# A change to a kernel

A Trainium2 kernel in raw Bass. Each change is traced through the code before it is run; then its result is given, and at the end why.

## The inputs

The reference program's inputs, by name, type and shape:

~~~text
x: float32 [8, 128, 128]
ctx_768: float32 [8, 128, 96]
mask_BxS_bf1: bool [8, 128]
mask_BxS2_bf1: bool [8, 128]
mask_BxS2_bk0: bool [8, 128]
L0_attn_Wq: float32 [128, 1024]
L0_attn_Wk: float32 [128, 1024]
L0_attn_Wv: float32 [128, 1024]
L0_attn_Wo: float32 [1024, 128]
L0_xattn_Wq: float32 [128, 512]
L0_xattn_Wk: float32 [96, 512]
L0_xattn_Wv: float32 [96, 512]
L0_xattn_Wout: float32 [512, 128]
L0_xattn_bout: float32 [128]
L0_ffn_router_w: float32 [8, 128]
L0_ffn_w1: float32 [8, 128, 512]
L0_ffn_b1: float32 [8, 512]
L0_ffn_w2: float32 [8, 512, 128]
L0_ffn_b2: float32 [8, 128]
L1_attn_Wq: float32 [16, 128, 64]
L1_attn_Wk: float32 [16, 128, 64]
L1_attn_Wv: float32 [16, 128, 64]
L1_attn_proj_w: float32 [128, 1024]
L1_attn_proj_b: float32 [128]
L1_xattn_Wq: float32 [128, 128]
L1_xattn_Wk: float32 [96, 128]
L1_xattn_Wv: float32 [96, 128]
L1_xattn_W_film_in: float32 [128, 256]
L1_xattn_b_film_in: float32 [256]
L1_xattn_W_film_out: float32 [128, 256]
L1_xattn_b_film_out: float32 [256]
L1_xattn_g_norm_in: float32 [128]
L1_xattn_b_norm_in: float32 [128]
L1_xattn_g_norm_out: float32 [128]
L1_xattn_b_norm_out: float32 [128]
L1_xattn_g_ffn: float32 [128]
L1_xattn_b_ffn: float32 [128]
L1_xattn_W1: float32 [128, 512]
L1_xattn_b1: float32 [512]
L1_xattn_W2: float32 [512, 128]
L1_xattn_b2: float32 [128]
L1_xattn_log_dt: float32 [128]
L1_xattn_A_re: float32 [128, 64]
L1_xattn_A_im: float32 [128, 64]
L1_xattn_C_re: float32 [128, 64]
L1_xattn_C_im: float32 [128, 64]
L1_xattn_D_skip: float32 [128]
L1_xattn_mod_gate: float32 []
L1_ffn_wqkv: float32 [2, 128, 1536]
L1_ffn_q_scale: float32 [2, 64]
L1_ffn_k_scale: float32 [2, 64]
L1_ffn_wo: float32 [2, 512, 128]
L1_ffn_ln_g: float32 [2, 128]
L1_ffn_ln_b: float32 [2, 128]
L1_ffn_w1: float32 [2, 128, 682]
L1_ffn_b1: float32 [2, 682]
L1_ffn_w2: float32 [2, 341, 128]
L1_ffn_b2: float32 [2, 128]
L2_attn_Wq: float32 [128, 128]
L2_attn_bq: float32 [128]
L2_attn_Wk: float32 [128, 128]
L2_attn_bk: float32 [128]
L2_attn_Wv: float32 [128, 128]
L2_attn_bv: float32 [128]
L2_attn_Wo: float32 [128, 128]
L2_attn_bo: float32 [128]
L2_attn_rel_k_emb: float32 [257, 8]
L2_attn_rel_v_emb: float32 [257, 8]
L2_xattn_Wq: float32 [128, 128]
L2_xattn_Wk: float32 [96, 128]
L2_xattn_Wv: float32 [96, 128]
L2_xattn_Wo: float32 [128, 128]
L2_ffn_gate_w: float32 [128, 8]
L2_ffn_w1: float32 [8, 128, 512]
L2_ffn_w2: float32 [8, 512, 128]
L3_attn_Wq_down: float32 [128, 1024]
L3_attn_Wk_down: float32 [128, 1024]
L3_attn_Wv_down: float32 [128, 1024]
L3_attn_Wq_up_c: float32 [64, 4]
L3_attn_Wq_up_e: float32 [64, 4]
L3_attn_Wk_up_c: float32 [64, 4]
L3_attn_Wk_up_e: float32 [64, 4]
L3_attn_Wv_up: float32 [64, 8]
L3_attn_Wc: float32 [128, 128]
L3_xattn_ln_x_g: float32 [96]
L3_xattn_ln_x_b: float32 [96]
L3_xattn_ln_l_g: float32 [128]
L3_xattn_ln_l_b: float32 [128]
L3_xattn_qn_g: float32 [64]
L3_xattn_kn_g: float32 [64]
L3_xattn_Wq: float32 [128, 128]
L3_xattn_Wkv: float32 [256, 96]
L3_xattn_Wlkv: float32 [256, 128]
L3_xattn_Wo: float32 [128, 128]
L3_xattn_bo: float32 [128]
L3_ffn_w_g: float32 [128, 8]
L3_ffn_c_fc: float32 [8, 128, 512]
L3_ffn_c_proj: float32 [8, 512, 128]
~~~

## The kernel

This version passes the check below. Parts that the changes do not touch are left out, as marked.

~~~python
import itertools
from contextlib import ExitStack
import numpy as np
import concourse.bass as bass
from concourse import mybir
LAYERS = (0, 1, 2, 3, 4, 5, 6, 7, 8, 9, 10, 11)
ALU = mybir.AluOpType
ACT = mybir.ActivationFunctionType
F32 = mybir.dt.float32
BF16 = mybir.dt.bfloat16
AX_X = mybir.AxisListType.X
ds = bass.ds
P = 128
B = 8
PAIRS = B // 2
D = 128
CTX = 96
BANK = 512
# ... lines 19 to 21 left out
    def __init__(self, sem, names, base=0):
        self.sem, self.names, self.now, self.base = sem, list(names), 0, base
# ... lines 24 to 27 left out
    def turn(self):
        return len(self.names)
# ... lines 30 to 42 left out
    def at(self, name, it=0):
        place = self.names.index(name)
        if isinstance(it, int) and it == self.last_turn:
            place -= sum(n in self.left_out for n in self.names[:place])
        return (it + 1) * len(self.names) + (self.base + place + 1)
# ... lines 48 to 53 left out
    def sbuf(self, name, shape, dt=F32):
        return self.ctx.enter_context(self.nc.sbuf_tensor(name, shape, dt))
    def sem(self, name):
        return self.ctx.enter_context(self.nc.semaphore(name))
    def marks(self, name, names):
        return Marks(self.sem(name), names)
    def count(self, name):
        if name not in self.counts:
            self.counts[name] = Count(self.sem(name))
        self.counts[name].base = self.counts[name].raised
        return self.counts[name]
    def loop_marks(self, name, names, loops):
        count = self.count(name)
# ... lines 67 to 77 left out
        for _ in range(n):
# ... lines 79 to 81 left out
        for _ in range(n):
# ... lines 83 to 93 left out
        self.tensor, self.at = tensor, 0
    def take(self, *shape):
        n = int(np.prod(shape))
        ap = self.tensor[:, self.at:self.at + n]
        self.at += n
        assert self.at <= self.tensor.shape[1], self.at
        if len(shape) == 2:
            ap = ap.rearrange("p (a b) -> p a b", a=shape[0])
        if len(shape) == 3:
            ap = ap.rearrange("p (a b c) -> p a b c", a=shape[0], b=shape[1])
        return ap
def for_heads(bias, n=4):
    return bias.unsqueeze(1).broadcast_to([bias.shape[0], n, bias.shape[1]])
def layer_l0_xattn(core, tag, w):
    nc, ps, norm = core.nc, core.ps, NormInBlock(core, ready=2)
    next_norm = NormInBlock(core, earlier=norm)
    H, K = 8, 64
    CH = H * K // P
# ... lines 112 to 121 left out
    rows = lambda n: slice(K * n, K * n + K)
    half = lambda h: slice(h * BANK, h * BANK + BANK)
    (ones_set, x_out, biased, filled, emptied, scores, tops, shifted, turned, exped, valued, inverse, normed, added) = (
        core.count(n) for n in (
            "ones_set", "x_out", "x_biased", "bank_filled", "bank_emptied", "attn_scores", "attn_tops", "attn_shifted",
            "attn_turned", "attn_exped", "attn_valued", "attn_inverse", "attn_normed", "attn_added"))
    TURNS = range(-1, B + 2)
    first = [("k", 0, 0), ("q", 0, 0), ("q", 0, 1)] + [("k", 0, i) for i in range(1, CH)]
# ... lines 130 to 133 left out
    order = list(first)
# ... lines 135 to 238 left out
            def empty(kind, n, *m):
                src = bank((kind, n, *m))
                m = m[0] if m else 0
                if kind == "k":
                    a = nc.scalar.copy(kT[:, m, half(n)], src[:, :])
                elif kind == "v":
                    a = nc.scalar.copy(vaug[:, n, :, 0:K], src[:, :].rearrange("p (h k) -> p h k", k=K))
                else:
                    a = nc.scalar.mul(qT[:, n % 2, 2 * m:2 * m + 2, :], src[:, :].rearrange("p (i t) -> p i t", i=2), K ** -0.5)
                a.then_inc(emptied.sem, emptied.up())
# ... lines 249 to 306 left out
        self.sem, self.raised, self.base = sem, 0, 0
    def up(self, by=1):
        self.raised += by
        return by
    def at(self, n, by=1):
        return self.base + (n + 1) * by
class NormInBlock:
    EVENTS = ("stats", "aggr", "eps", "rstd", "xn", "turned")
    def __init__(self, core, src=None, out=None, earlier=None, ready=0):
        self.core, self.nc, self.ready = core, core.nc, ready
        self.src, self.out = core.x if src is None else src, core.xn if out is None else out
        self.counts = [core.count(f"norm_{n}") for n in self.EVENTS] if earlier is None else earlier.counts
        self.stats, self.aggr, self.eps, self.rstd, self.xn, self.turned = self.counts
# ... lines 320 to 331 left out
        nc, core, half = self.nc, self.core, B // 2
# ... lines 333 to 342 left out
        core, half = self.core, B // 2
# ... lines 344 to 356 left out
        core, half = self.core, B // 2
# ... lines 358 to 360 left out
        rows = slice(half * h, half * h + half)
# ... lines 362 to 373 left out
    def __init__(self, core, c, wo, more=None, o=None):
        self.core, self.nc, self.wo = core, core.nc, wo
# ... lines 376 to 531 left out
    nc, ps, norm = core.nc, core.ps, NormInBlock(core, ready=1)
    ahead = NormInBlock(core, earlier=norm)
# ... lines 534 to 538 left out
        core.count(n) for n in ("ones_set", "keys_made", "values_made", "keys_out", "keys_read",
                                                "keys_out1", "values_out", "x_out", "queries_made", "queries_out"))
    keys_dve = core.count("moved")
    half = lambda h: slice(h * BANK, h * BANK + BANK)
    made = lambda bank: ps[bank][:, :].rearrange("p (b h d) -> p b h d", b=4, h=16)
# ... lines 544 to 633 left out
    nc, ps, norm = core.nc, core.ps, NormInBlock(core, ready=1)
    ahead = NormTwice(core, core.xn, earlier=norm)
# ... lines 636 to 643 left out
    (ones_set, eff_made, eff_out, x_out, made, rotated, k_summed, q_summed, keys_out, values_made, values_out) = (
        core.count(n) for n in ("ones_set", "eff_made", "eff_out", "x_out", "made", "rotated",
                                                "k_summed", "q_summed", "keys_out", "values_made", "values_out"))
# ... lines 647 to 792 left out
class Route:
    BANK_OF_SCORES = 7
    def __init__(self, core, tag, c, w):
        self.core, self.nc, self.tag = core, core.nc, tag
        self.wr, self.tri = w.take(8), w.take(P)
        self.gates, self.val, self.prob = c.take(8, B), c.take(B, 8), c.take(B, 8)
        self.spare, self.top, self.col, self.total = c.take(B, 16), c.take(B, 8), c.take(B), c.take(B)
        self.picks, self.before = [c.take(B, 8) for _ in range(2)], [c.take(B, 8) for _ in range(2)]
# ... lines 801 to 803 left out
        at = 64 * n
# ... lines 805 to 807 left out
    def pe(self, pe):
        for b in range(B):
            mm = self.nc.tensor.matmul(self.scores()[:, b * 8:(b + 1) * 8], self.core.xnT[:, b * P:(b + 1) * P], self.wr,
                                       start=True, stop=True)
        mm.then_inc(self.scored.sem, self.scored.up())
# ... lines 813 to 825 left out
        link = Link(dve, self.chain)
# ... lines 827 to 835 left out
        nc.vector.tensor_tensor(self.gates.rearrange("p e b -> p b e"), pick, over_experts(self.total), ALU.mult) \
            .then_inc(self.done.sem, self.done.up())
# ... lines 838 to 850 stand in the diff
        zeros = c.take(6 * (B + 4), 8)
        self.lows, self.zeros = lows, zeros
        self.sums = [[zeros[:, (B + 4) * (3 * k + i):(B + 4) * (3 * k + i + 1), :] for i in range(3)] for k in range(2)]
        self.picks = [self.sums[k][0][:, 4:, :] for k in range(2)]
        self.left, self.kept = [c.take(B, 16) for _ in range(2)], [c.take(B, 8) for _ in range(2)]
        self.spots, self.row, self.given = c.take(2 * B, n), c.take(2 * B), c.take(2 * B)
        self.cleared, self.placed, self.sourced = (core.count(f"route_{n}") for n in ("cleared", "chosen", "gates"))
    def of(self, k):
        return slice(B * k, B * k + B)
    def pool(self, pool):
        self.nc.gpsimd.memset(self.lows, self.LOW).then_inc(self.cleared.sem, self.cleared.up())
        self.nc.gpsimd.memset(self.zeros, 0.0).then_inc(self.cleared.sem, self.cleared.up())
    def pe_counts(self, pe, k):
# ... lines 864 to 866 left out
        mm = nc.tensor.matmul(counts, ones, self.before[k].rearrange("p b e -> p (b e)"), start=False, stop=(k == 0))
        if k == 1:
            mm = nc.tensor.matmul(self.by_batch(counts), ones, self.before[0][:, B - 1:B, :].broadcast_to([P, B, 8]),
                                  start=False, stop=True)
        mm.then_inc(self.counted.sem, self.counted.up())
    def dve_pick(self, link, k, values):
        nc, src = self.nc, self.values if k == 0 else self.left[0]
        one, two, four = self.sums[k]
# ... lines 875 to 883 left out
    def dve_place(self, dve, link, k):
# ... lines 885 to 887 left out
        link(nc.vector.scalar_tensor_tensor(out=kept, in0=counts, scalar=self.CAP + 0.5, in1=self.picks[k],
                                            op0=ALU.is_lt, op1=ALU.mult))
# ... lines 890 to 893 left out
        nc.vector.tensor_copy(self.core.places[:, mine], self.row[:, mine]).then_inc(self.placed.sem, self.placed.up())
    def dve(self, dve):
        nc, val, prob, kept = self.nc, self.val, self.prob, self.kept
        scores = self.by_batch(self.scores())
        link = self.link = Link(dve, self.chain)
# ... lines 899 to 912 left out
        link(nc.vector.reciprocal(self.total, self.total))
        link(nc.vector.tensor_tensor(prob, prob, over_experts(self.total), ALU.mult))
# ... lines 915 to 923 stand in the diff
        nc.vector.tensor_reduce(self.given, self.spots, AX_X, ALU.add).then_inc(self.sourced.sem, self.sourced.up())
def expert_beside(buffer, width, e):
    at = width + 2 * BANK * e
    return buffer[:, at:at + BANK], buffer[:, at + BANK:at + 2 * BANK]
def mixture(core, tag, c, buffer, w1, w2, act_func, route, aside=None):
    nc, ps, x, norm = core.nc, core.ps, core.x, NormInBlock(core, ready=2)
    other = None if aside is None else NormInBlock(core, aside, aside, earlier=norm)
    ahead = NormInBlock(core, earlier=norm if other is None else other)
    E, HC = 8, 4
    UNITS, COUNTS_AT, ASIDE_AT = 2 * E, 2, 4
    UP_BANKS, Y_BANKS = (0, 1, 2, 3), (4, 5, 6)
    beside = [expert_beside(buffer, core.width[tag], e) for e in range(2)]
    wa, wb = [a for a, _ in beside], [b.rearrange("p (c d) -> p c d", c=HC) for _, b in beside]
    hT = [c.take(HC, BANK) for _ in range(2)]
    half = lambda h: slice(h * BANK, h * BANK + BANK)
    x_out, up_made, up_out, down_made, added = (core.count(n) for n in (
        "x_out", "expert_up", "expert_act", "expert_down", "expert_added"))
    loads = [core.count(f"expert_weights{s}") for s in range(2)]
    with nc.Block(tag, no_gpsimd_drain=True) as block:
        @block.sync
        def _(sp):
            for e in range(2, E):
                sp.wait_ge(down_made.sem, down_made.at(2 * (e - 2) + 1))
                load = loads[e % 2]
                sp.dma_start(wa[e % 2], w1[e]).then_inc(load.sem, load.up(16))
                sp.dma_start(wb[e % 2].rearrange("p c d -> p (c d)"), w2[e]).then_inc(load.sem, load.up(16))
        @block.gpsimd
        def _(pool):
            for h in range(2):
                norm.pool(pool, h)
            if other is not None:
                pool.wait_ge(norm.xn.sem, norm.batch(norm.xn, B - 1))
# ... lines 956 to 959 left out
        def _(pe):
            def up(u):
                e, h = u // 2, u % 2
                if h == 0 and e < 2:
                    pe.wait_ge(core.expert_ahead[e], 32 * (EXPERTS_AHEAD.index(tag) + 1))
                elif h == 0:
                    pe.wait_ge(loads[e % 2].sem, loads[e % 2].at(e // 2 - 1, 32))
                for i in range(HC):
                    if u > 0:
                        pe.wait_ge(up_out.sem, up_out.at((u - 1) * HC + i))
                    nc.tensor.matmul(ps[UP_BANKS[i]][:, :], wa[e % 2][:, i * P:(i + 1) * P], core.xnT[:, half(h)],
                                     start=True, stop=True).then_inc(up_made.sem, up_made.up())
            def down(u):
# ... lines 973 to 976 left out
                for t in range(4):
                    for i in range(HC):
                        mm = nc.tensor.matmul(ps[Y_BANKS[u % 3]][:, t * P:(t + 1) * P], hT[h][:, i, t * P:(t + 1) * P],
# ... lines 980 to 1035 left out
def pe_logits(core, pe, tag, wr, done):
    pe.wait_ge(*core.w_loaded[tag])
    for b in range(B):
        mm = core.nc.tensor.matmul(core.ps[0][:, b * 8:(b + 1) * 8], core.xnT[:, b * P:(b + 1) * P], wr,
                                   start=True, stop=True)
    mm.then_inc(done.sem, done.up())
# ... lines 1042 to 1065 left out
def layer_l2_ffn(core, tag, w, w1, w2):
    c = Carve(core.scratch)
# ... lines 1068 to 1101 stand in the diff
            for first, last in ((2, 5), (5, 8)):
                to, rest = slice(first - 2, last - 2), slice(first, last)
# ... lines 1104 to 1145 stand in the diff
                e, h = jobs[j]
                if e < 2:
                    pe.wait_ge(core.expert_ahead[e], 32 * (EXPERTS_AHEAD.index(tag) + 1))
                else:
                    pe.wait_ge(load.sem, load.at(0, 64))
                tokens = takenT[:, (e - FIRST) * CAP:(e - FIRST) * CAP + CAP] if h is None else core.xnT[:, half(h)]
                for i in chunks:
                    if j > 0:
                        pe.wait_ge(up_out.sem, up_out.at((j - 1) * HC + i))
                    nc.tensor.matmul(ps[UP_BANKS[i]][:, 0:N(j)], wa[e][:, i * P:(i + 1) * P], tokens,
                                     start=True, stop=True).then_inc(up_made.sem, up_made.up())
            def down(j):
                e, h = jobs[j]
# ... lines 1159 to 1168 stand in the diff
                pe.wait_ge(fetched[g].sem, fetched[g].at(0, 16))
                if g == 0:
                    pe.wait_ge(route.done.sem, route.done.at(0))
# ... lines 1172 to 1180 stand in the diff
            up(0, range(2))
            norm.pe(pe, 1, Y_BANKS[1])
            up(0, range(2, HC))
            pe.wait_ge(*core.w_loaded[tag])
            pe.wait_ge(x_out.sem, x_out.at(1))
            route.pe(pe)
# ... lines 1187 to 1191 left out
            down(A - 1)
            turn(0)
            turn(1)
            for j in range(A, len(jobs) + 1):
                if j < Z:
# ... lines 1197 to 1204 stand in the diff
        def _(act):
            act.wait_ge(norm.turned.sem, norm.half(norm.turned, 0))
            nc.scalar.copy(core.xnT[:, half(0)], ps[Y_BANKS[0]][:, :]).then_inc(x_out.sem, x_out.up())
            core.load_table(ACT.Gelu)
            def empty(g):
                act.wait_ge(filled.sem, filled.at(g))
                n = (groups[g].stop - groups[g].start) * P
                nc.scalar.copy(takenT[:, 4 * P * g:4 * P * g + n], ps[TURN_BANKS[g]][:, 0:n]) \
                    .then_inc(emptied.sem, emptied.up())
            for j in range(len(jobs)):
                if j == 1:
                    core.load_table(ACT.Exp)
                    route.act(act)
                    core.load_table(ACT.Gelu)
# ... lines 1219 to 1226 stand in the diff
                    act.wait_ge(up_made.sem, up_made.at(j * HC + i))
                    nc.scalar.activation(hT[j % 2][:, i, 0:N(j)], ps[UP_BANKS[i]][:, 0:N(j)], ACT.Gelu) \
                        .then_inc(up_out.sem, up_out.up())
        @block.vector
        def _(dve):
            def add(j):
                e, h = jobs[j]
# ... lines 1234 to 1289 stand in the diff
    CAP = int(P * 2.0 / E) + 1
    N = B * CAP
    PARTS = ((0, 3), (3, 6), (6, 8))
    c = Carve(core.scratch)
    wr, b1, b2, tri, order = w.take(E), w.take(E, HC), w.take(E), w.take(P), w.take(CAP)
    placed, scored = w.take(B, E, CAP), w.take(B, E, CAP)
    given = [w.take(B, P)[0:CAP * (last - first)] for first, last in PARTS]
    wa, wb = c.take(E, HC * P), c.take(E, HC, D)
    taken, yT = c.take(E, B, CAP), c.take(B, E, CAP)
    hT = [c.take(HC, N) for _ in range(2)]
# ... lines 1300 to 1302 left out
    UP_BANKS, DOWN_BANKS, TURN_BANK, OUT_BANKS = (0, 1, 2), (3, 4), 5, (6, 7)
    half = lambda h: slice(h * BANK, h * BANK + BANK)
    flat = lambda ap: ap.rearrange("p a b -> p (a b)")
    (chain, logits_done, shifted, exp_done, ready, turned, chosen, back, masked, counted, x_out, found,
     weighed, gathered, copied, up, gelu, down, down_out, filled, emptied, spread, added) = (
        core.count(n) for n in (
            "route_chain", "route_logits", "route_shifted", "route_exp", "route_by_token", "route_by_expert",
            "route_chosen", "route_gates", "route_picks", "route_counts", "x_out", "attn_tops",
            "attn_shifted", "attn_scores", "qk_out", "attn_projected", "attn_exped", "attn_valued", "attn_outs",
            "bank_filled", "bank_emptied", "attn_turned", "attn_added"))
    weights_loaded = [core.count(f"expert_weights{n}") for n in range(2)]
    turns = [("given", k, h) for k in range(3) for h in range(2)] + [("out", k, h) for k in range(3) for h in range(2)]
    at = {1: {0: turns[0], 1: turns[1]}, 2: {0: turns[2], 1: turns[3]}, 3: {0: turns[4], 1: turns[5]},
          5: {0: turns[6], 1: turns[7]}, 7: {0: turns[8], 1: turns[9]}, 9: {0: turns[10], 1: turns[11]}}
    spread_at = {6: 0, 8: 1, 10: 2}
    with nc.Block(tag, no_gpsimd_drain=True) as block:
        @block.sync
        def _(sp):
            for n in range(2):
                four, load = slice(4 * n, 4 * n + 4), weights_loaded[n]
                sp.dma_start(wa[:, four, :], w1[four].rearrange("e p f -> p e f")).then_inc(load.sem, load.up(16))
                sp.dma_start(wb[:, four].rearrange("p e c d -> p e (c d)"), w2[four].rearrange("e p f -> p e f")) \
                    .then_inc(load.sem, load.up(16))
# ... lines 1326 to 1332 left out
        def _(pe):
# ... lines 1334 to 1363 left out
            def turn(task):
                kind, k, h = task
                f = next(fills)
                if f > 0:
                    pe.wait_ge(emptied.sem, emptied.at(f - 1))
                first, last = PARTS[k]
                if kind == "given":
                    pe.wait_ge(weighed.sem, weighed.at(2 * h + 1))
                else:
                    pe.wait_ge(down_out.sem, down_out.at(last - 1))
                for i in range(4):
                    src = (scored if kind == "given" else yT)[:, 4 * h + i, first:last, :].rearrange("p e c -> p (e c)")
                    t = nc.tensor.transpose(ps[TURN_BANK][0:CAP * (last - first), i * P:(i + 1) * P], src,
                                            core.ident[:, :])
                t.then_inc(filled.sem, filled.up())
# ... lines 1379 to 1462 left out
            def empty(task):
                kind, k, h = task
                f = next(fills)
                dve.wait_ge(filled.sem, filled.at(f))
                if kind == "out" and k > 0:
                    dve.wait_ge(spread.sem, spread.at(2 * (k - 1) + 1))
                rows = slice(0, CAP * (PARTS[k][1] - PARTS[k][0]))
                dst = given[k] if kind == "given" else y[rows]
                nc.vector.tensor_copy(flat(dst[:, 4 * h:4 * h + 4, :]), ps[TURN_BANK][rows, :]) \
                    .then_inc(emptied.sem, emptied.up())
# ... lines 1473 to 1486 left out
def layer_l0_attn(core, tag, w):
    nc, ps, norm = core.nc, core.ps, NormInBlock(core)
    ahead = NormInBlock(core, earlier=norm)
    CH, K = 8, 64
# ... lines 1491 to 1493 left out
    ek, ekT, us, gg, mm = c.take(CH, P), c.take(CH * P), c.take(CH * P), c.take(CH, D), c.take(D)
# ... lines 1495 to 1500 left out
     sums_act, heads_made, inverse, scaled, joined, joined_out, projected, added) = (
        core.count(n) for n in (
            "x_out", "keys_out1", "keys_out", "keys_made", "attn_tops", "attn_exped", "attn_turned", "qk_out",
            "exped_left", "queries_made", "queries_out", "attn_shifted", "attn_scores", "attn_inverse", "attn_normed",
            "attn_valued", "attn_outs", "attn_projected", "attn_added"))
# ... lines 1506 to 1657 left out
def layer_l1_attn(core, tag, w):
    nc, ps, norm = core.nc, core.ps, NormInBlock(core)
    ahead = NormInBlock(core, earlier=norm)
# ... lines 1661 to 1673 left out
    tokens = lambda ap: ap.rearrange("p (b t) -> p b t", b=2)
    rows = lambda n: slice(K * n, K * n + K)
    half = lambda h: slice(h * BANK, h * BANK + BANK)
    (x_out, filled, emptied, emptied_dve, stored, loaded0, loaded1, scores, tops, exped, inverse, scaled, turned,
     copied, valued, outs, added) = (
        core.count(n) for n in (
            "x_out", "bank_filled", "bank_emptied", "attn_back", "v_stored", "v_loaded0", "v_loaded1",
            "attn_scores", "attn_tops", "attn_exped", "attn_inverse", "attn_normed", "attn_turned",
            "attn_shifted", "attn_valued", "attn_outs", "attn_added"))
# ... lines 1683 to 1703 left out
    with nc.Block(tag, no_gpsimd_drain=True) as block:
# ... lines 1705 to 1831 left out
            def empty(u, m):
                src = bank("in", u, m)
                if m < 4:
                    b = 2 * u + m // 2
                    if b >= 2:
                        act.wait_ge(stored.sem, stored.at(b - 2, 16))
                    a = nc.scalar.copy(vtok[:, b % 2, m % 2 * BANK:m % 2 * BANK + BANK], src[:, :])
                else:
                    a = nc.scalar.mul(*placed(u, m, src))
                a.then_inc(emptied.sem, emptied.up())
# ... lines 1842 to 1877 left out
        def _(dve):
# ... lines 1879 to 1883 left out
            for n in TURNS:
# ... lines 1885 to 1902 left out
                for u, m in projections(n):
                    if by_dve(("in", u, m)):
# ... lines 1905 to 1907 left out
                        if m < 4:
                            b = 2 * u + m // 2
                            if b >= 2:
                                dve.wait_ge(stored.sem, stored.at(b - 2, 16))
# ... lines 1912 to 1941 left out
def layer_l3_xattn(core, tag, w):
# ... lines 1943 to 1953 left out
    shift, prob = c.take(2, BANK), c.take(8, P).rearrange("p (h n) t -> p h n t", h=2)
    ss, rn, power = c.take(2 * B), c.take(2 * B), c.take(2 * B)
# ... lines 1956 to 1962 stand in the diff
    rows = lambda h: slice(K * h, K * h + K)
    flat = lambda ap: ap.rearrange("p a b -> p (a b)")
# ... lines 1965 to 1977 left out
    with nc.Block(tag, no_gpsimd_drain=True) as block:
        @block.gpsimd
        def _(pool):
# ... lines 1981 to 1987 left out
            pool.wait_ge(*core.w_loaded[tag])
# ... lines 1989 to 1998 left out
        def _(pe):
# ... lines 2000 to 2004 left out
            pe.wait_ge(*core.w_loaded[tag])
# ... lines 2006 to 2470 left out
def layer_l1_ffn(core, tag, w):
    nc, ps = core.nc, core.ps
    DEPTH, HID, H, K, HF = 2, 341, 8, 64, D // 2
    WIDTHS = [P, P, HID - 2 * P]
    CHUNKS = len(WIDTHS)
# ... lines 2476 to 2478 left out
    GATED_BANKS, DOWN_BANK = (((0, 1), (2, 3), (0, 1)), ((2, 3), (6, 7), (2, 3))), (5, 1)
# ... lines 2480 to 2672 left out
            def up(d, h, i):
                n, m = chunk_at(d, h, i), WIDTHS[i]
                if n >= 2:
                    pe.wait_ge(gated.sem, gated.at(n - 2))
                pe.wait_ge(taken.sem, taken.at(hand_at(d, (5, 8)[h])))
                for part in range(2):
                    mm = nc.tensor.matmul(ps[GATED_BANKS[h][i][part]][0:m, :],
                                          w1[d][:, part * HID + i * P:part * HID + i * P + m], xn2T[:, half(h)],
                                          start=True, stop=True)
                mm.then_inc(up_made.sem, up_made.up())
# ... lines 2683 to 2762 left out
            def take(d, n, bank):
                act.wait_ge(handed.sem, handed.at(hand_at(d, n)))
                if n > 0:
                    a = nc.scalar.activation(xn2T[:, (n - 1) * P:n * P], ps[bank][:, HF:HF + P], ACT.Identity,
                                             bias=lb[d], scale=lg[d])
                if n < B:
                    a = nc.scalar.copy(moved[:, n % 2, :], ps[bank][:, 0:HF])
                a.then_inc(taken.sem, taken.up())
# ... lines 2771 to 2867 left out
            def add(d, g):
                dve.wait_ge(projected.sem, projected.at(g))
                if d > 0:
                    dve.wait_ge(joined.sem, joined.at(2 * (d - 1) + g % 8 // 4))
                nc.vector.tensor_tensor(res[:, g % 8, :], res[:, g % 8, :], ps[O_BANKS[1]][:, Y_AT:Y_AT + D], ALU.add) \
                    .then_inc(added.sem, added.up())
# ... lines 2874 to 2972 left out
SSM = 64
TAPS = 16
SEGMENTS = P // TAPS
# ... lines 2976 to 3007 left out
def conv_kernels(core, pool, part):
    nc, s = core.nc, core.ssm
    N, R, S = SSM, TAPS, SEGMENTS
# ... lines 3011 to 3350 left out
def state_space_out(core, tag, c, toe, u, scale_out, shift_out, w1, w2, b1, b2, gf, bf, g_out, b_out):
    nc, ps = core.nc, core.ps
    GROUPS, HC = D // 16, 4
# ... lines 3354 to 3365 left out
    with nc.Block(tag, no_gpsimd_drain=True) as block:
# ... lines 3367 to 3437 left out
        def _(dve):
# ... lines 3439 to 3454 left out
            for h in range(2):
                dve.wait_ge(down.sem, down.at(h))
                dve.wait_ge(biased.sem, biased.at(h))
                part = u[:, in_half(h), :].rearrange("p b d -> p (b d)")
                nc.vector.tensor_tensor(part, part, ps[4 + h][:, :], ALU.add).then_inc(summed.sem, summed.up())
                dve.wait_ge(summed.sem, summed.at(h))
                last.dve_stats(dve, h)
                last.dve_xn(dve, h)
                part = core.xn[:, in_half(h), :]
                dve.wait_ge(last.xn.sem, last.batch(last.xn, B // 2 * h + B // 2 - 1))
                nc.vector.tensor_tensor(part, part, every(g_out), ALU.mult).then_inc(scaled.sem, scaled.up())
# ... lines 3466 to 3481 left out
def wide(*parts):
    out = []
    for a in parts:
        a = np.asarray(a)
        a = a.reshape(a.shape[0], -1)
        out.append(np.pad(a, ((0, P - a.shape[0]), (0, 0))))
    return np.ascontiguousarray(np.concatenate(out, 1))
# ... lines 3489 to 3491 left out
def lay_weights(i):
    g = {k: np.asarray(v) for k, v in i.items()}
    every = lambda a: np.broadcast_to(a[None], (P, a.shape[0]))
    lay = {}
    lay["l0_xattn"] = wide(g["L0_xattn_Wq"], g["L0_xattn_Wk"], g["L0_xattn_Wv"],
                           rows(g["L0_xattn_Wout"]), every(g["L0_xattn_bout"]))
    of_four = (np.arange(P)[:, None] % 32 // 8 == np.arange(4)[None, :]).astype(np.float32)
    lay["l2_xattn"] = wide(*[g[f"L2_xattn_W{n}"] for n in "qkvo"], of_four)
    lay["l2_ffn"] = wide(g["L2_ffn_gate_w"])
    tri = np.triu(np.ones((P, P), np.float32))
# ... lines 3502 to 3508 stand in the diff
    heads = lambda a: a.transpose(1, 0, 2).reshape(D, 16 * 64)
    proj = g["L1_attn_proj_w"].T.reshape(16, 64, D).transpose(1, 0, 2)
    lay["l1_attn"] = wide(*[heads(g[f"L1_attn_W{n}"]) for n in "qkv"], np.concatenate([proj, proj]),
# ... lines 3512 to 3579 left out
SCRATCH = 25088
def build(nc, x_in, ctx_in, ctxk_in, masks_in, text_in, ssm_in, out, weights, experts):
    names = [LAYER_NAMES[n] for n in LAYERS]
    with ExitStack() as ctx:
# ... lines 3584 to 3605 left out
        core.band_bf = core.sbuf("band_bf", [P, P], BF16)
        core.ones_bf = core.sbuf("ones_bf", [P, P], BF16)
        core.key_bias, core.lat_key_bias = core.sbuf("key_bias", [P, B * P], BF16), core.sbuf("lat_bias", [P, B, 2 * P], BF16)
        core.banks = ctx.enter_context(nc.psum_tensor("bank", [P, 8 * BANK], F32))
        core.ps = [core.banks[:, n * BANK:(n + 1) * BANK] for n in range(8)]
# ... lines 3611 to 3622 stand in the diff
        prepared, core.stored = core.sem("constants_ready"), core.sem("out_stored")
        core.out = out.rearrange("b s d -> s b d")
        FIRST, first_width = 2 * 8 * P, weights[names[0]].shape[1]
# ... lines 3626 to 3628 left out
        def load_weights(eng, n):
            name = names[n]
            width = weights[name].shape[1]
            eng.dma_start(wbuf[n % 2][:, 0:width], weights[name]).then_inc(buffer_loaded[n % 2], 16)
            if name in EXPERTS_AHEAD:
                for e in range(2):
                    first, second = expert_beside(wbuf[n % 2], width, e)
                    eng.dma_start(first, experts[name + "_w1"][e]).then_inc(core.expert_ahead[e], 16)
                    eng.dma_start(second, experts[name + "_w2"][e]).then_inc(core.expert_ahead[e], 16)
        with nc.Block("start", no_gpsimd_drain=True) as block:
            @block.sync
            def _(sp):
                sp.dma_start(core.ssm.inputs, ssm_in).then_inc(core.ssm.loaded, 16)
                sp.dma_start(wbuf[0][:, 0:FIRST], weights[names[0]][:, 0:FIRST]).then_inc(core.first_loaded, 16)
                sp.dma_start(core.x[:, :, :], x_in.rearrange("b s d -> s b d")).then_inc(core.x_loaded, 16)
                sp.dma_start(wbuf[0][:, FIRST:first_width], weights[names[0]][:, FIRST:]).then_inc(buffer_loaded[0], 16)
                sp.dma_start(core.ctxT[:CTX, :], ctx_in).then_inc(core.inputs_loaded, 16)
                sp.dma_start(core.mask_bytes[:, :], masks_in.broadcast_to([P, 2 * B * P])) \
                    .then_inc(core.inputs_loaded, 16)
# ... lines 3648 to 3656 stand in the diff
            @block.vector
# ... lines 3658 to 3660 left out
            def _(pool):
                nc.gpsimd.memset(core.zeros[:, :], 0.0).then_inc(zeros_made, 1)
# ... lines 3663 to 3679 left out
                nc.gpsimd.memset(core.ident[:, :], 0.0).then_inc(prepared, 1)
# ... lines 3681 to 3695 left out
        with nc.Block("finish", no_gpsimd_drain=True) as block:
            @block.sync
            def _(sp):
                sp.wait_ge(core.stored, 32)
# ... lines 3700 to 3705 left out
def kernel(**inputs):
# ... lines 3707 to 3717 left out
    lay = lay_weights(g)
# ... lines 3719 to 3731 left out
~~~

## The check

Each version is built for the chip and then run in the instruction-level simulator with its race detector on. The run must end, and the outputs must be finite and agree with the reference within bounds. A version can fail by a data race, a semaphore race, a deadlock, NaN or inf, wrong values, a read of memory that it has not written, or a refusal by the build. The simulator fills memory that was never written with NaN and refuses most reads of bytes that still belong to an earlier tile.

## Change 1, to the kernel above

~~~diff
--- before.py
+++ after.py
@@ -838,13 +838,15 @@
 class RouteToPlaces(Route):
     CAP = int(2 * 1.25 * B * P // 8)
     CAP += CAP % 2
-    FIRST, LAST = 2, 6
-    ROWS = (LAST - FIRST) * CAP
+    FIRST, LAST = 2, 7
+    TILES = -(-(LAST - FIRST) * CAP // P)
+    ROWS = TILES * P
     LOW = -3.0e38
     def __init__(self, core, tag, c, w):
         super().__init__(core, tag, c, w)
         n = self.LAST - self.FIRST
-        self.first_row, self.unread = w.take(2 * B, n), w.take(2 * B)
+        self.first_row, self.unread, self.tokens = w.take(2 * B, n), w.take(2 * B), w.take(B)
+        self.idle = w.take(self.TILES)
         lows = c.take(2 * B, 16)
         self.values, tops = lows[:, 0:B, :], lows[:, B:2 * B, :]
         self.tops = [tops[:, :, 8 * k:8 * k + 8] for k in range(2)]
@@ -915,9 +917,8 @@
         link(nc.vector.tensor_tensor(val, kept[0], kept[1], ALU.add))
         nc.vector.tensor_tensor(self.gates.rearrange("p e b -> p b e"), val, prob, ALU.mult) \
             .then_inc(self.done.sem, self.done.up())
-    def dve_sources(self, dve):
+    def dve_given(self, dve):
         nc, some, link = self.nc, slice(self.FIRST, self.LAST), self.link
-        link(nc.vector.tensor_scalar(self.core.sources[:, :], self.row, self.ROWS - 1.0, None, ALU.min))
         for k in range(2):
             link(nc.vector.tensor_tensor(self.spots[:, self.of(k), :], self.kept[k][:, :, some], self.prob[:, :, some],
                                          ALU.mult))
@@ -1068,34 +1069,42 @@
     mixture(core, tag, c, w.tensor, w1, w2, ACT.Gelu_apprx_tanh, Route(core, tag, c, w),
             aside=core.ctxk)
 def layer_l3_ffn(core, tag, w, w1, w2):
-    nc, ps, x, norm = core.nc, core.ps, core.x, NormInBlock(core, ready=2)
+    nc, ps, x, norm = core.nc, core.ps, core.x, NormInBlock(core, out=core.rows[:, :, 0:D], ready=2)
     E, HC = 8, 4
     c = Carve(core.scratch)
     route = RouteToPlaces(core, tag, c, w)
-    CAP, FIRST, LAST, ROWS = route.CAP, route.FIRST, route.LAST, route.ROWS
-    TILES = -(-ROWS // P)
+    CAP, FIRST, LAST, TILES = route.CAP, route.FIRST, route.LAST, route.TILES
     dense = lambda experts: [(e, h) for e in experts for h in range(2)]
-    jobs = dense(range(FIRST)) + [(e, None) for e in range(FIRST, LAST)] + dense(range(LAST, E))
-    A, Z = 2 * FIRST, 2 * FIRST + LAST - FIRST
+    jobs = dense(range(FIRST)) + [(LAST, 0)] + [(e, None) for e in range(FIRST, LAST)] + [(LAST, 1)]
+    A, Z = 2 * FIRST + 1, 2 * FIRST + 1 + LAST - FIRST
     UP_BANKS, Y_BANKS = (0, 1, 2, 3), (4, 5, 6)
-    TURN_BANKS = (7, Y_BANKS[A % 3], 7)
+    TURN_BANKS = (7, Y_BANKS[A % 3], 7, 7)
+    HALF = P // 2
     wa_rest, wb_rest = c.take(E - 2, HC * P), c.take(E - 2, HC, D)
     beside = [expert_beside(w.tensor, core.width[tag], e) for e in range(2)]
     wa = [a for a, _ in beside] + [wa_rest[:, e, :] for e in range(E - 2)]
     wb = [b.rearrange("p (c d) -> p c d", c=HC) for _, b in beside] + [wb_rest[:, e] for e in range(E - 2)]
     hT = [c.take(HC, BANK) for _ in range(2)]
-    taken, takenT = c.take(TILES, D), c.take(TILES * P)
-    made, back = [c.take(3, D) for _ in range(FIRST, LAST)], c.take(2 * B, D)
+    taken, takenT = c.take(TILES, D + 1), c.take(TILES * P)
+    made, back, sent = c.take(TILES, D), c.take(2 * B, D), c.take(TILES)
+    assert c.at <= SCRATCH - B * (D + 1)
     half = lambda h: slice(h * BANK, h * BANK + BANK)
     flat = lambda ap: ap.rearrange("p a b -> p (a b)")
     groups = [slice(g, min(g + 4, TILES)) for g in range(0, TILES, 4)]
     x_out, up_made, up_out, down_made, added, filled, emptied = (core.count(n) for n in (
         "x_out", "expert_up", "expert_act", "expert_down", "expert_added", "bank_filled", "bank_emptied"))
-    load = core.count("rows_loaded")
-    put, stored = core.count("rows_put"), core.count("rows_stored")
-    fetched = [core.count(f"rows_fetched{g}") for g in range(3)]
-    returned = [core.count(f"rows_returned{g}") for g in range(4)]
+    load, summed = core.count("experts_loaded"), core.count("rows_summed")
+    put, stored = [core.count(f"rows_put{n}") for n in range(3)], core.count("rows_stored")
+    fetched = [core.count(f"rows_fetched{g}") for g in range(4)]
+    returned = [core.count(f"rows_returned{n}") for n in range(4)]
+    named, named_again, to_send = (core.count(n) for n in ("rows_named", "rows_named_again", "rows_to_send"))
     N = lambda j: BANK if jobs[j][1] is not None else CAP
+    def pieces(j):
+        s = j - A
+        t = s * CAP // P
+        if s % 2:
+            return [(0, HALF, t, HALF), (HALF, P, t + 1, 0), (HALF + P, P, t + 2, 0)]
+        return [(0, P, t, 0), (P, P, t + 1, 0), (2 * P, HALF, t + 2, 0)]
     with nc.Block(tag, no_gpsimd_drain=True) as block:
         @block.sync
         def _(sp):
@@ -1104,42 +1113,49 @@
                 sp.dma_start(wa_rest[:, to, :], w1[rest].rearrange("e p f -> p e f")).then_inc(load.sem, load.up(16))
                 sp.dma_start(wb_rest[:, to].rearrange("p e c d -> p e (c d)"), w2[rest].rearrange("e p f -> p e f")) \
                     .then_inc(load.sem, load.up(16))
-            sp.wait_ge(put.sem, put.at(2 * B - 1, 16))
+            for n, count in enumerate((4, 4, 8)):
+                sp.wait_ge(put[n].sem, put[n].at(0, 16 * count))
             for g, tiles in enumerate(groups):
                 sp.dma_start(taken[:, tiles, :], core.taken_dram[tiles.start * P:tiles.stop * P, :]
                              .rearrange("(t p) d -> p t d", p=P)).then_inc(fetched[g].sem, fetched[g].up(16))
-            for j in range(A, Z):
-                s = j - A
-                sp.wait_ge(added.sem, added.at(j))
-                sp.dma_start(core.made_dram[s * CAP:s * CAP + 2 * P, :].rearrange("(t p) d -> p t d", p=P),
-                             made[s][:, 0:2, :]).then_inc(stored.sem, stored.up(16))
-                sp.dma_start(core.made_dram[s * CAP + 2 * P:s * CAP + CAP, :], made[s][0:CAP - 2 * P, 2, :]) \
-                    .then_inc(stored.sem, stored.up(16))
+            sp.wait_ge(stored.sem, stored.at(0, 16 * TILES))
+            for h in range(2):
+                for k in range(2):
+                    first = 1 + (B * k + 4 * h) * P
+                    sp.dma_start(back[:, B * k + 4 * h:B * k + 4 * h + 4, :],
+                                 core.made_dram[first:first + 4 * P, :].rearrange("(t p) d -> p t d", p=P)) \
+                        .then_inc(returned[2 * h + k].sem, returned[2 * h + k].up(16))
             for h in range(2):
                 four = slice(4 * h, 4 * h + 4)
-                sp.wait_ge(added.sem, added.at(len(jobs) - 2 + h))
+                sp.wait_ge(summed.sem, summed.at(2 * h + 1))
                 sp.dma_start(core.out[:, four, :], x[:, four, :]).then_inc(core.stored, 16)
         @block.gpsimd
         def _(pool):
             route.pool(pool)
             for h in range(2):
                 norm.pool(pool, h)
+            pool.wait_ge(*core.w_loaded[tag])
+            nc.gpsimd.tensor_scalar(core.rows[:, :, D], route.tokens, 1.0, None, ALU.mult).then_inc(named.sem, named.up())
             pool.wait_ge(core.taken_cleared, 16)
+            pool.wait_ge(core.made_cleared, 16)
             norm.wait_xn(pool, B - 1)
+            pool.wait_ge(named.sem, named.at(0))
             for k in range(2):
                 pool.wait_ge(route.placed.sem, route.placed.at(k))
                 for b in range(B):
                     n = B * k + b
+                    if k == 1 and b % 4 == 0:
+                        pool.wait_ge(named_again.sem, named_again.at(b // 4))
+                    to = put[2 if k else b // 4]
                     nc.gpsimd.indirect_dma_start(core.taken_dram, bass.IndirectOffsetOnAxis(core.places[:, n:n + 1], 0),
-                                                 core.xn[:, b, :], None).then_inc(put.sem, put.up(16))
-            pool.wait_ge(route.sourced.sem, route.sourced.at(0))
-            pool.wait_ge(stored.sem, stored.at(2 * (LAST - FIRST) - 1, 16))
-            for b in range(B):
-                for k in range(2):
-                    n = B * k + b
-                    nc.gpsimd.indirect_dma_start(back[:, n, :], None, core.made_dram,
-                                                 bass.IndirectOffsetOnAxis(core.sources[:, n:n + 1], 0)) \
-                        .then_inc(returned[b // 2].sem, returned[b // 2].up(16))
+                                                 core.rows[:, b, :], None).then_inc(to.sem, to.up(16))
+            pool.wait_ge(to_send.sem, to_send.at(0))
+            for t in range(TILES):
+                last = min((t * P + P - 1) // CAP, LAST - FIRST - 1)
+                n = min(P, (LAST - FIRST) * CAP - t * P)
+                pool.wait_ge(added.sem, added.at(A + last))
+                nc.gpsimd.indirect_dma_start(core.made_dram, bass.IndirectOffsetOnAxis(core.sources[0:n, t:t + 1], 0),
+                                             made[0:n, t, :], None).then_inc(stored.sem, stored.up(16))
         @block.tensor
         def _(pe):
             def up(j, chunks=range(HC)):
@@ -1159,10 +1175,10 @@
                 pe.wait_ge(up_out.sem, up_out.at(j * HC + HC - 1))
                 if j >= 3:
                     pe.wait_ge(added.sem, added.at(j - 3))
-                for t in range(0, N(j), P):
-                    n = min(P, N(j) - t)
+                for n, (t, width, _, part) in enumerate([(P * t, P, 0, 0) for t in range(4)] if h is not None else pieces(j)):
                     for i in range(HC):
-                        mm = nc.tensor.matmul(ps[Y_BANKS[j % 3]][0:n, t:t + P], hT[j % 2][:, i, t:t + n], wb[e][:, i, :],
+                        mm = nc.tensor.matmul(ps[Y_BANKS[j % 3]][part:part + width, n * P:(n + 1) * P],
+                                              hT[j % 2][:, i, t:t + width], wb[e][:, i, :],
                                               start=(i == 0), stop=(i == HC - 1))
                 mm.then_inc(down_made.sem, down_made.up())
             def turn(g):
@@ -1172,9 +1188,9 @@
                 elif g == 1:
                     pe.wait_ge(added.sem, added.at(A - 3))
                 else:
-                    pe.wait_ge(emptied.sem, emptied.at(0))
+                    pe.wait_ge(emptied.sem, emptied.at(2 * (g - 2)))
                 for t in range(groups[g].start, groups[g].stop):
-                    m = nc.tensor.transpose(ps[TURN_BANKS[g]][:, t % 4 * P:(t % 4 + 1) * P], taken[:, t, :], core.ident[:, :])
+                    m = nc.tensor.transpose(ps[TURN_BANKS[g]][:, t % 4 * P:(t % 4 + 1) * P], taken[:, t, 0:D], core.ident[:, :])
                 m.then_inc(filled.sem, filled.up())
             norm.pe(pe, 0, Y_BANKS[0])
             pe.wait_ge(x_out.sem, x_out.at(0))
@@ -1197,8 +1213,8 @@
                     pe.wait_ge(emptied.sem, emptied.at(((j - A + 1) * CAP - 1) // (4 * P)))
                 if j < len(jobs):
                     up(j)
-                if j == A:
-                    turn(2)
+                if j in (A, A + 1):
+                    turn(2 + j - A)
                 if j > A:
                     down(j - 1)
         @block.scalar
@@ -1219,8 +1235,8 @@
                 if j == A:
                     empty(0)
                     empty(1)
-                if j == A + 1:
-                    empty(2)
+                if j in (A + 1, A + 2):
+                    empty(1 + j - A)
                 if j >= 2:
                     act.wait_ge(down_made.sem, down_made.at(j - 2))
                 for i in range(HC):
@@ -1234,56 +1250,60 @@
                 dve.wait_ge(down_made.sem, down_made.at(j))
                 bank = ps[Y_BANKS[j % 3]]
                 if h is None:
-                    s = j - A
-                    n = CAP - 2 * P
-                    nc.vector.tensor_copy(flat(made[s][:, 0:2, :]), bank[:, 0:2 * P])
-                    v = nc.vector.tensor_copy(made[s][0:n, 2, :], bank[0:n, 2 * P:3 * P])
+                    _, _, half_tile, part = pieces(j)[0 if (j - A) % 2 else 2]
+                    full_tile = pieces(j)[1][2] - (0 if (j - A) % 2 else 1)
+                    half_at, full_at = (0, P) if (j - A) % 2 else (2 * P, 0)
+                    nc.vector.tensor_copy(flat(made[:, full_tile:full_tile + 2, :]), bank[:, full_at:full_at + 2 * P])
+                    v = nc.vector.tensor_copy(made[part:part + HALF, half_tile, :],
+                                              bank[part:part + HALF, half_at:half_at + P])
                 else:
-                    if j >= 2 and j != Z and j != Z + 1:
-                        dve.wait_ge(added.sem, added.at(j - 2))
-                    elif j >= Z:
-                        dve.wait_ge(added.sem, added.at(A - 2 + h))
-                    if j >= len(jobs) - 2:
-                        dve.wait_ge(summed.sem, summed.at(4 * h + 3))
+                    if j >= 2:
+                        dve.wait_ge(added.sem, added.at(j - 2 if j < A else 3))
                     for t in range(4):
                         b = 4 * h + t
                         v = nc.vector.scalar_tensor_tensor(
                             out=x[:, b, :], in0=bank[:, t * P:(t + 1) * P], scalar=route.gates[:, e, b:b + 1],
                             in1=x[:, b, :], op0=ALU.mult, op1=ALU.add)
                 v.then_inc(added.sem, added.up())
-            def take_back(g):
-                dve.wait_ge(returned[g].sem, returned[g].at(0, 64))
-                dve.wait_ge(added.sem, added.at(Z + g // 2))
-                for k in range(2):
-                    if k == 1:
-                        dve.wait_ge(summed.sem, summed.at(2 * g))
-                    for b in (2 * g, 2 * g + 1):
-                        n = B * k + b
-                        v = nc.vector.scalar_tensor_tensor(out=x[:, b, :], in0=back[:, n, :],
-                                                           scalar=route.given[:, n:n + 1], in1=x[:, b, :],
-                                                           op0=ALU.mult, op1=ALU.add)
-                    v.then_inc(summed.sem, summed.up())
-            summed = core.count("rows_summed")
+            def take_back(h, k):
+                dve.wait_ge(returned[2 * h + k].sem, returned[2 * h + k].at(0, 16))
+                if k == 1:
+                    dve.wait_ge(summed.sem, summed.at(2 * h))
+                for b in range(4 * h, 4 * h + 4):
+                    n = B * k + b
+                    v = nc.vector.scalar_tensor_tensor(out=x[:, b, :], in0=back[:, n, :], scalar=route.given[:, n:n + 1],
+                                                       in1=x[:, b, :], op0=ALU.mult, op1=ALU.add)
+                v.then_inc(summed.sem, summed.up())
+            def name_again(h):
+                dve.wait_ge(put[h].sem, put[h].at(0, 64))
+                column = core.rows[:, 4 * h:4 * h + 4, D]
+                nc.vector.tensor_scalar(column, column, float(B * P), None, ALU.add) \
+                    .then_inc(named_again.sem, named_again.up())
             norm.dve(dve)
             dve.wait_ge(norm.turned.sem, norm.half(norm.turned, 1))
             dve.wait_ge(x_out.sem, x_out.at(0))
             nc.vector.tensor_copy(core.xnT[:, half(1)], ps[Y_BANKS[1]][:, :]).then_inc(x_out.sem, x_out.up())
             route.dve(dve)
             dve.wait_ge(route.done.sem, route.done.at(0))
-            for j in range(A):
+            name_again(0)
+            add(0)
+            name_again(1)
+            for j in range(1, A):
                 add(j)
-            route.dve_sources(dve)
-            for j in range(A, Z):
+            route.dve_given(dve)
+            for g in range(4):
+                dve.wait_ge(fetched[g].sem, fetched[g].at(0, 16))
+            route.link(nc.vector.scalar_tensor_tensor(out=sent, in0=taken[:, :, D], scalar=0.5, in1=route.idle,
+                                                      op0=ALU.is_lt, op1=ALU.mult))
+            route.link(nc.vector.tensor_tensor(sent, sent, taken[:, :, D], ALU.add))
+            nc.vector.tensor_copy(core.sources[:, :], sent).then_inc(to_send.sem, to_send.up())
+            for j in range(A, len(jobs)):
                 add(j)
             dve.wait_ge(route.sourced.sem, route.sourced.at(0))
-            add(Z)
-            take_back(0)
-            add(Z + 1)
-            take_back(1)
-            add(Z + 2)
-            take_back(2)
-            take_back(3)
-            add(Z + 3)
+            dve.wait_ge(added.sem, added.at(Z))
+            for h in range(2):
+                for k in range(2):
+                    take_back(h, k)
 def layer_l0_ffn(core, tag, w, w1, w2):
     nc, ps, norm = core.nc, core.ps, NormInBlock(core, ready=2)
     E, HC = 8, 4
@@ -1956,7 +1976,7 @@
     ss2, rn2 = c.take(8), c.take(8)
     top, inv, o, oT = c.take(2, 2), c.take(4), c.take(2, P), c.take(2, P)
     norm = NormTwice(core, core.xn, ready=2)
-    ahead = NormInBlock(core, earlier=norm)
+    ahead = NormInBlock(core, out=core.rows[:, :, 0:D], earlier=norm)
     half = lambda h: slice(h * BANK, h * BANK + BANK)
     in_half = lambda h: slice(B // 2 * h, B // 2 * (h + 1))
     in_step = lambda s: slice(2 * s, 2 * s + 2)
@@ -3502,7 +3522,10 @@
     cap, first, last = RouteToPlaces.CAP, RouteToPlaces.FIRST, RouteToPlaces.LAST
     unread = RouteToPlaces.ROWS + np.arange(2 * B)[None, :] * P + np.arange(P)[:, None]
     first_row = (np.arange(last - first) * cap - 1)[None, None, :] - unread[:, :, None]
-    lay["l3_ffn"] = wide(g["L3_ffn_w_g"], tri - 1, first_row.astype(np.float32), unread.astype(np.float32))
+    tokens = 1.0 + np.arange(B)[None, :] * P + np.arange(P)[:, None]
+    idle = 1.0 + (2 * B + np.arange(RouteToPlaces.TILES)[None, :]) * P + np.arange(P)[:, None]
+    lay["l3_ffn"] = wide(g["L3_ffn_w_g"], tri - 1, first_row.astype(np.float32), unread.astype(np.float32),
+                         tokens.astype(np.float32), idle.astype(np.float32))
     lay["l0_ffn"] = wide(g["L0_ffn_router_w"].T, g["L0_ffn_b1"].reshape(8, 4, P).transpose(2, 0, 1),
                          g["L0_ffn_b2"].T, tri, np.broadcast_to(np.arange(1, 34, dtype=np.float32), (P, 33)))
     lay["l0_attn"] = wide(rows(g["L0_attn_Wq"].T), rows(g["L0_attn_Wo"]), g["L0_attn_Wk"], rows(g["L0_attn_Wv"].T))
@@ -3611,12 +3634,13 @@
         buffer_loaded = [core.sem(f"weights{n}_loaded") for n in range(2)]
         core.w_loaded = {name: (buffer_loaded[n % 2], 16 * (n // 2 + 1)) for n, name in enumerate(names)}
         core.conv_dram = nc.dram_tensor("conv_kernels", (P, 2 * P), F32, kind="Internal")
-        core.taken_dram = nc.dram_tensor("rows_of_tokens", (RouteToPlaces.ROWS + 2 * B * P, D), F32, kind="Internal").ap()
-        core.made_dram = nc.dram_tensor("rows_of_experts", (RouteToPlaces.ROWS, D), F32, kind="Internal").ap()
+        core.taken_dram = nc.dram_tensor("rows_of_tokens", (RouteToPlaces.ROWS + 2 * B * P, D + 1), F32, kind="Internal").ap()
+        core.made_dram = nc.dram_tensor("rows_of_experts", (1 + 2 * B * P + RouteToPlaces.ROWS, D), F32, kind="Internal").ap()
         core.places = core.sbuf("places", [P, 2 * B], mybir.dt.uint32)
-        core.sources = core.sbuf("sources", [P, 2 * B], mybir.dt.uint32)
-        core.zeros = core.sbuf("zeros", [P, D])
-        core.taken_cleared = core.sem("rows_cleared")
+        core.sources = core.sbuf("sources", [P, RouteToPlaces.TILES], mybir.dt.uint32)
+        core.rows = core.scratch[:, SCRATCH - B * (D + 1):].rearrange("p (b d) -> p b d", d=D + 1)
+        core.zeros = core.sbuf("zeros", [P, D + 1])
+        core.taken_cleared, core.made_cleared = core.sem("rows_cleared"), core.sem("made_rows_cleared")
         core.v_dram = nc.dram_tensor("values", (2, P, 16 * 64), F32, kind="Internal")
         core.first_loaded, core.x_loaded, core.inputs_loaded = (
             core.sem(n) for n in ("first_weights_loaded", "x_loaded", "inputs_loaded"))
@@ -3648,9 +3672,11 @@
                 sp.dma_start(core.text_bytes[:, :], text_in).then_inc(core.inputs_loaded, 16)
                 sp.dma_start(core.ctxk[:, :, :], ctxk_in.rearrange("b s d -> s b d")).then_inc(core.inputs_loaded, 16)
                 sp.wait_ge(zeros_made, 1)
-                n = -(-RouteToPlaces.ROWS // P)
+                n = RouteToPlaces.TILES
                 sp.dma_start(core.taken_dram[0:n * P, :].rearrange("(t p) d -> p t d", p=P),
-                             core.zeros[:, :].unsqueeze(1).broadcast_to([P, n, D])).then_inc(core.taken_cleared, 16)
+                             core.zeros[:, :].unsqueeze(1).broadcast_to([P, n, D + 1])).then_inc(core.taken_cleared, 16)
+                sp.dma_start(core.made_dram[1:1 + 2 * B * P, :].rearrange("(t p) d -> p t d", p=P),
+                             core.zeros[:, 0:D].unsqueeze(1).broadcast_to([P, 2 * B, D])).then_inc(core.made_cleared, 16)
             @block.scalar
             def _(act):
                 conv_angles_act(core, act)
~~~

### Trace

1. The hunks in order.
- RouteToPlaces: LAST 6→7, TILES and ROWS recomputed; w.take of tokens (8) and idle (13).
- dve_sources becomes dve_given; the write of core.sources is removed.
- Head of layer_l3_ffn: norm writes core.rows; jobs reordered; TURN_BANKS gains a fourth entry; scratch carve and semaphores change; pieces() added.
- sp: waits on three put semaphores, four fetches, one stored wait, four plain loads of back.
- Pool: names column D, scatters rows of 129, then scatters made into made_dram.
- PE: down() uses pieces; turn() waits and four groups. ACT: empties of groups 2 and 3.
- DVE: add, take_back, name_again, computation of sent.
- layer_l3_xattn: ahead writes core.rows. lay_weights: two more parts. build: DRAM sizes, rows, zeros, a second clear.

2. Constants. CAP = 2·1.25·1024//8 = 320. TILES = -(-5·320//128) = -(-1600//128) = 13, and ROWS = 1664. Weight parts are 8, 128, 16·5 = 80, 16, 8, 13, and the takes ask for the same in the same order. The unread rows run from 1664 to 1664+2047 = 3711, inside 3712 rows. Idle runs from 1+16·128 = 2049 to 2049+1663 = 3712, inside 1+2048+1664 = 3713 rows.

3. Does the carve reach `core.rows`? Route takes 656 floats (192+128+64+16+128+128). RouteToPlaces takes 256+576+256+128+80+32 = 1328. The layer takes 3072+3072+4096+1677+1664+1664+2048+13 = 17306. The sum is 19290, and the assertion allows 25088−1032 = 24056. It holds even with small left-out takes. Whether the l3_xattn carve stays below 24056 is decided by left-out lines.

4. Jobs: 0..3 are experts 0 and 1, job 4 is (7,0), jobs 5..9 are experts 2..6, job 10 is (7,1); A = 5, Z = 10. Weights: sp raises load four times by 16, and up waits `load.at(0, 64)`. Job 4 therefore sees all of wa[7].

5. pieces. s=0: tiles 0, 1 and the lower half of 2. s=1: t=320//128=2, so partitions 64..127 of tile 2, then 3 and 4, token offsets 0, 64, 192. s=2: t=5. s=3: t=7, upper half. s=4: t=10, lower half of 12. Every row is covered once. In add, odd s reads columns 0..127 at partitions 64.. into the half tile and columns 128..383 into t+1, t+2. Even s reads 0..255 into t, t+1 and 256..383 into t+2. These agree with the `n * P` columns of the matmuls.

6. Is the output at partitions 64..127 legal, and does its start flag harm a neighbour? A 64-column tile at position 64 fits the tile rule. The Trainium skill's PSUM page says a first_mm clears bits over the bank and written quadrants, not data. Each piece runs all four i before the next piece starts, so no open group loses its bits. DVE reads partitions 64..127 and writes the same partitions of made.

7. Turns. Banks are 7, 6, 7, 7. turn(1) waits added.at(2), and job 2 was the last user of bank 6 (2%3=2). turn(2) waits emptied.at(0), turn(3) waits emptied.at(2). On PE, j=5 does up(5), turn(2). j=6 waits emptied.at(639//512=1), then up(6), turn(3), down(5). Job 5 also uses bank 6, and emptied.at(1) precedes it. Later waits are 959//512=1, 1279//512=2, 1599//512=3.

8. Could ACT and PE cross? ACT at j=6 runs empty(2), whose fill is PE's turn(2) at j=5. ACT at j=7 runs empty(3), whose fill is turn(3) at j=6, after emptied.at(2). Its next wait, down_made.at(5), follows turn(3) on PE. No cycle.

9. Pool writes column D under `named`, waits for it, then issues k=0 puts: batches 0..3 raise put[0] to 64, batches 4..7 raise put[1] to 64. name_again(h) waits that whole 64 before rewriting its four cells. For k=1, pool waits named_again.at(0) at b=0 and at(1) at b=4. put[2] reaches 128. Can name_again(1) collide with k=1 reads of batches 0..3? It touches only rows[:, 4:8, D]; bytes are disjoint.

10. Does placing name_again(0) before add(0) hang DVE? It needs placed(0), already raised by route.dve, and the pool's clears and norm. PE's left-out counts had to precede `added.at(0)` before as well, since add(0) stood after route.dve. name_again(1) follows add(0), which needs only down(0). Then fetches depend on put[2], which depends on both names, already given. No wait returns to a later DVE instruction.

11. Are all cells of taken[:, :, D] defined? The start block clears rows 0..1663 at width 129 from zeros [P,129], memset whole; pool waits taken_cleared before scattering. sp waits 64, 64, 128 before fetching. DVE waits all four fetches. An empty row gives 0 < 0.5, so sent = idle; a filled row keeps 1..2048. The casts are of small exact integers. link separates the dependent steps; to_send releases pool. idle is covered by PE's w_loaded wait and the score chain.

12. Scatter of made. Tile t waits added.at(A+last): t=0 gives last 0, t=2 gives 383//320=1, t=7 gives 1023//320=3, t=12 is capped at 4 with n=64. Each waits for both experts that share the tile. The two copies of one add carry one increment on the second; the Trainium skill calls VectorE's queue strict FIFO. stored gets 13·16=208, exactly `16 * TILES`. The destination rows are unique: token rows by (k,b,p), idle rows by (t,p). made_cleared is waited before, so back's rows 1..2048 are all written.

13. back: first = 1+(8k+4h)·128, four tiles, matching the token numbering. returned[2h+k] gets one DMA of 16, waited as 16. Dropped choices read zero and given is zero.

14. x updates: j=2 waits added(0), j=3 waits added(1), j=4 (half 0) waits added(2), j=10 (half 1) waits added(3). take_back waits added.at(10); summed runs 0..3 in order, k=1 waits 2h, and sp stores on 2h+1. No half is read early.

15. norm with another out: the constructor already accepts out, and `other` passes core.ctxk. rows[:, :, 0:D] is a strided view, fp32 aligned at 516 bytes. ahead in l3_xattn and norm in l3_ffn name the same buffer. Bodies of the norm methods and the definition of core.scratch are left out, so no fault can be shown there. Eight net added semaphores against the 256 on the core, of which some are reserved, cannot be totalled.

16. Weighing: no fault follows from printed lines. The riskiest new access is the column rewrite in rows between the two scatters, closed by `dve.wait_ge(put[h].sem, put[h].at(0, 64))` and pool's wait on named_again. Remaining doubt is the scratch tail during l3_xattn. The forecast is a pass.

Verdict before the run: it passes the check (chance of passing: 79 in 100).

### Result

The version passed the check.

## Why change 1 passed

A near version failed with a data race:

~~~text
RaceCondition: Single-core race (core 0)
WRITE(rows_of_experts) without proper synchronization with prior op WRITE(rows_of_experts) that updates rows_stored to 16, but this WRITE only waited on rows_stored >= 0. Both are SDMA packets (numbered per (queue, engine) ring, over the whole run, in the order their producers registered them): prior is packets on SWDGE queue 0 (qPoolDynamic) engines 6,7,8,9,10,11,12,13,14,15 (#16 on engine 0); current is packets on SWDGE queue 0 (qPoolDynamic) engines 0,1,2,3,4,5,6,7,8,9,10,11,12,13,14,15 (#17 on engine 0): the two DMAs spray these bytes over their engines differently (or the simulator does n [cut]
[cut]
~~~

From that version to this one (the hunks that bear on the fault; 2 others are left out):

~~~diff
--- before.py
+++ after.py
@@ -847,4 +847,5 @@
         n = self.LAST - self.FIRST
         self.first_row, self.unread, self.tokens = w.take(2 * B, n), w.take(2 * B), w.take(B)
+        self.idle = w.take(self.TILES)
         lows = c.take(2 * B, 16)
         self.values, tops = lows[:, 0:B, :], lows[:, B:2 * B, :]
@@ -1293,5 +1294,8 @@
             for g in range(4):
                 dve.wait_ge(fetched[g].sem, fetched[g].at(0, 16))
-            nc.vector.tensor_copy(core.sources[:, :], taken[:, :, D]).then_inc(to_send.sem, to_send.up())
+            route.link(nc.vector.scalar_tensor_tensor(out=sent, in0=taken[:, :, D], scalar=0.5, in1=route.idle,
+                                                      op0=ALU.is_lt, op1=ALU.mult))
+            route.link(nc.vector.tensor_tensor(sent, sent, taken[:, :, D], ALU.add))
+            nc.vector.tensor_copy(core.sources[:, :], sent).then_inc(to_send.sem, to_send.up())
             for j in range(A, len(jobs)):
                 add(j)
@@ -3520,6 +3524,7 @@
     first_row = (np.arange(last - first) * cap - 1)[None, None, :] - unread[:, :, None]
     tokens = 1.0 + np.arange(B)[None, :] * P + np.arange(P)[:, None]
+    idle = 1.0 + (2 * B + np.arange(RouteToPlaces.TILES)[None, :]) * P + np.arange(P)[:, None]
     lay["l3_ffn"] = wide(g["L3_ffn_w_g"], tri - 1, first_row.astype(np.float32), unread.astype(np.float32),
-                         tokens.astype(np.float32))
+                         tokens.astype(np.float32), idle.astype(np.float32))
     lay["l0_ffn"] = wide(g["L0_ffn_router_w"].T, g["L0_ffn_b1"].reshape(8, 4, P).transpose(2, 0, 1),
                          g["L0_ffn_b2"].T, tri, np.broadcast_to(np.arange(1, 34, dtype=np.float32), (P, 33)))
@@ -3631,5 +3636,5 @@
         core.conv_dram = nc.dram_tensor("conv_kernels", (P, 2 * P), F32, kind="Internal")
         core.taken_dram = nc.dram_tensor("rows_of_tokens", (RouteToPlaces.ROWS + 2 * B * P, D + 1), F32, kind="Internal").ap()
-        core.made_dram = nc.dram_tensor("rows_of_experts", (1 + 2 * B * P, D), F32, kind="Internal").ap()
+        core.made_dram = nc.dram_tensor("rows_of_experts", (1 + 2 * B * P + RouteToPlaces.ROWS, D), F32, kind="Internal").ap()
         core.places = core.sbuf("places", [P, 2 * B], mybir.dt.uint32)
         core.sources = core.sbuf("sources", [P, RouteToPlaces.TILES], mybir.dt.uint32)
~~~

The easiest place to break is pool's loop of 13 scatters into `core.made_dram`. Between them it waits only on `added`, and the wait for all of `stored`, 16·13 = 208, is sp's, before the loads of `back`. The scatters may therefore overlap, and are safe only if no two write one row. The DMA skill page gives the rule: two DMAs through one engine are not ordered, and only a completion semaphore orders them.

Filled rows carry 1 to 2048, one per choice and token. An unfilled row of `taken` carries 0 from the clear. The near version copied `taken[:, :, D]` straight into `core.sources`, so every unfilled row aimed at row 0 of `rows_of_experts`. Its message reports two writes of that tensor, the prior one raising `rows_stored` to 16 and the later waiting only for 0. It names no row; row 0 is the likely one.

Here `op0=ALU.is_lt, op1=ALU.mult` against `route.idle` turns each 0 into 1 + (16 + t)·128 + p, from 2049 to 3712, different for every tile and partition. The DRAM tensor has 1 + 2048 + 1664 = 3713 rows, so they fit, beyond every token row. No wait or order was added between the scatters; the shared address was removed.

The trace in hindsight. The forecast was right. Step 12 decided it with "The destination rows are unique: token rows by (k,b,p), idle rows by (t,p)", supported by step 11's "sent = idle" and step 2's 3713 rows. Step 16 ranked the column rewrite in `core.rows` as riskiest, while the near run broke at the scatter into `made_dram`. Steps 3 and 15 left the scratch tail in the earlier layer, the norm bodies and the semaphore total to left-out lines, and step 10 leaned on unseen PE and route lines. The pass settles those doubts for the build and the simulator; a chip was not run.

To carry over. When a loop of indirect scatters has no completion wait between its DMAs, check that their row indices never repeat across DMAs, including the index an unfilled slot gets by default, even if nothing reads that row.
